# A change to a kernel

A Trainium2 kernel in Tile for eight cores. Each change is traced through the code before it is run; then its result is given, and at the end why.

## The inputs

From the reference program:

~~~python
kernel_name = 'mk_adj_resnorm_d1_adj_r2_c05e53'
_drawn_inputs = setup_float32
def setup_float32(seed: int=0):
    np.random.seed(seed)
    _w = jnp.asarray
    def _rec_inputs():
        import jax
        import jax.numpy as jnp
        _gk = jax.random.key(0)
        x = -0.0004039 + 1 * jax.random.normal(jax.random.fold_in(_gk, 1), (32, 256, 384), jnp.float32)
        _a = jax.random.bernoulli(jax.random.fold_in(_gk, 2), 0.03125, (32, 256, 256))
        _af = _a.astype(jnp.float32)
        adj = _af
        return (x, adj)
    x, adj = _rec_inputs()
    def _L0_gnn_setup():
        import jax, jax.numpy as jnp
        import numpy as np
        B, L, H = (8, 1024, 384)
        LN_EPS = 1e-12
        key = jax.random.key(0)
        ks = jax.random.split(key, 10)
        hidden_state = jax.random.normal(ks[0], (B, L, H), dtype=jnp.float32)
        adjacency = jax.random.randint(ks[1], (B, L, L), 0, 2).astype(jnp.float32)
        bound = 1.0 / np.sqrt(H)
        W_left = jax.random.normal(ks[2], (H, H), dtype=jnp.float32) * np.sqrt(2.0 / (H + H))
        b_left = jax.random.uniform(ks[3], (H,), minval=-bound, maxval=bound, dtype=jnp.float32)
        W_self = jax.random.normal(ks[4], (H, H), dtype=jnp.float32) * np.sqrt(2.0 / (H + H))
        b_self = jax.random.uniform(ks[5], (H,), minval=-bound, maxval=bound, dtype=jnp.float32)
        W_right = jax.random.normal(ks[6], (H, H), dtype=jnp.float32) * np.sqrt(2.0 / (H + H))
        b_right = jax.random.uniform(ks[7], (H,), minval=-bound, maxval=bound, dtype=jnp.float32)
        gamma = jnp.ones((H,), dtype=jnp.float32)
        beta = jnp.zeros((H,), dtype=jnp.float32)
        return {'hidden_state': hidden_state, 'adjacency': adjacency, 'W_left': W_left, 'b_left': b_left, 'W_self': W_self, 'b_self': b_self, 'W_right': W_right, 'b_right': b_right, 'gamma': gamma, 'beta': beta}
    _L0_gnn_all = _L0_gnn_setup()
    _L0_gnn_in = {k: v for k, v in _L0_gnn_all.items() if k in ('W_left', 'b_left', 'W_self', 'b_self', 'W_right', 'b_right', 'gamma', 'beta')}
    del _L0_gnn_all
    return {'x': x, 'adj': adj, 'L0_gnn_W_left': _L0_gnn_in['W_left'], 'L0_gnn_b_left': _L0_gnn_in['b_left'], 'L0_gnn_W_self': _L0_gnn_in['W_self'], 'L0_gnn_b_self': _L0_gnn_in['b_self'], 'L0_gnn_W_right': _L0_gnn_in['W_right'], 'L0_gnn_b_right': _L0_gnn_in['b_right'], 'L0_gnn_gamma': _L0_gnn_in['gamma'], 'L0_gnn_beta': _L0_gnn_in['beta']}
def setup_float32(seed=0):
    import zlib
    import numpy as np
    out = dict(_drawn_inputs(seed))
    spreads = {'L0_gnn_gamma': (1.0, 0.2), 'L0_gnn_beta': (0.0, 0.1)}
    factors = {'L0_gnn_b_self': 8.0}
    for name, (base, spread) in spreads.items():
        noise = np.random.default_rng([zlib.crc32(name.encode()), seed]).standard_normal(out[name].shape)
        drawn = base * np.exp(spread * noise) if base else spread * noise
        out[name] = jnp.asarray(drawn.astype(out[name].dtype))
    for name, factor in factors.items():
        out[name] = (out[name] * factor).astype(out[name].dtype)
    return out
def setup_inputs():
    return {k: jnp.asarray(v).astype(jnp.bfloat16) for k, v in setup_float32(0).items()}
~~~

## The kernel

This version passes the check below.

~~~python
import numpy as np
from concourse import bass, mybir
from concourse.libnrt import PhysicalAddress, get_dma_mask_from_physical, logical_to_physical_core_id
from concourse.masks import make_identity
ACT = mybir.ActivationFunctionType
ALU = mybir.AluOpType
AX = mybir.AxisListType
BF = mybir.dt.bfloat16
F32 = mybir.dt.float32
NAMES = ("left", "self", "right")
G, L, H, KT = 4, 256, 384, 3
def input_shard_spec():
    cores = ("core_a", "core_b", "hbm")
    return {"x": (cores, None, None), "adj": (cores, None, None)}
def kernel(tc, ins, outs):
    nc = tc.nc
    x, adj, out = ins["x"], ins["adj"], outs[0]
    W = [ins["L0_gnn_W_" + n] for n in NAMES]
    b = [ins["L0_gnn_b_" + n] for n in NAMES]
    scale = float(1.0 / np.sqrt(np.float32(H)))
    with (
        tc.tile_pool(name="sb", bufs=1) as sb,
        tc.tile_pool(name="tp", bufs=2, space=bass.MemoryType.PSUM) as tpp,
        tc.tile_pool(name="up", bufs=1, space=bass.MemoryType.PSUM) as upp,
        tc.tile_pool(name="pj", bufs=3, space=bass.MemoryType.PSUM) as pjp,
        tc.tile_pool(name="cx", bufs=1, space=bass.MemoryType.PSUM) as cxp,
    ):
        T = lambda shape, dt, name: sb.tile(shape, dt, name=name)
        xs = [T([128, 2, H], BF, f"x{g}") for g in range(G)]
        ads = [T([128, 2, L], BF, f"a{g}") for g in range(G)]
        ws = [T([128, KT, H], BF, f"w{j}") for j in range(3)]
        braw = T([128, 3, H], BF, "braw")
        bb = T([128, 3, H], BF, "bb")
        gam = T([128, H], BF, "gam")
        bet = T([128, H], BF, "bet")
        def load_x(g):
            nc.sync.dma_start(out=xs[g][:], in_=x[g].rearrange("(t p) d -> p t d", p=128))
        def load_a(g):
            nc.sync.dma_start(out=ads[g][:], in_=adj[g].rearrange("(t p) d -> p t d", p=128))
        nc.scalar.preload_act_table_set("natural_log_exp_and_others")
        ones = T([128, 128], BF, "ones")
        nc.vector.memset(ones[:], 1.0 / 128.0)
        ctr = T([128, 1], BF, "ctr")
        nc.vector.memset(ctr[:], -1.0 / H)
        c = [cxp.tile([128, 512], F32, name=f"c{lt}") for lt in range(2)]
        def load_w(j):
            nc.sync.dma_start(out=ws[j][:], in_=W[j].rearrange("(t p) d -> p t d", p=128))
        load_x(0)
        load_w(0)
        for j in range(3):
            nc.sync.dma_start(out=braw[:, j, :], in_=b[j][:].unsqueeze(0).broadcast_to([128, H]))
        load_w(1)
        load_w(2)
        load_a(0)
        load_x(1)
        nc.sync.dma_start(out=gam[:], in_=ins["L0_gnn_gamma"][:].unsqueeze(0).broadcast_to([128, H]))
        load_a(1)
        nc.sync.dma_start(out=bet[:], in_=ins["L0_gnn_beta"][:].unsqueeze(0).broadcast_to([128, H]))
        for g in range(2, G):
            load_x(g)
            load_a(g)
        def warm(n):
            for _ in range(n):
                nc.tensor.matmul(c[0][:, 0:128], lhsT=ones[:], rhs=ones[:], start=True, stop=True)
        ident = T([128, 128], BF, "ident")
        make_identity(nc, ident[:])
        msk = T([128, 3, 128], BF, "msk")
        nc.gpsimd.memset(msk[:], 1.0)
        nc.gpsimd.affine_select(out=msk[:, 0, :], in_=msk[:, 0, :], compare_op=ALU.is_gt, fill=0.0,
                                base=0, pattern=[[-1, 128]], channel_multiplier=1)
        nc.gpsimd.tensor_copy(msk[:, 1, :], ident[:])
        nc.gpsimd.affine_select(out=msk[:, 2, :], in_=msk[:, 2, :], compare_op=ALU.is_gt, fill=0.0,
                                base=0, pattern=[[1, 128]], channel_multiplier=-1)
        eps5 = T([128, 1], F32, "eps5")
        nc.gpsimd.memset(eps5[:], 1e-5)
        V = [T([128, 2, 3, 386], BF, f"v{g}") for g in range(G)]
        for g in range(G):
            nc.gpsimd.memset(V[g][:, :, :, 384:386], 1.0)
        bx = [T([128, 2, H], BF, f"bx{g}") for g in range(G)]
        for g in range(G):
            nc.gpsimd.tensor_tensor(out=bx[g][:], in0=xs[g][:], in1=bet[:].unsqueeze(1).broadcast_to([128, 2, H]), op=ALU.add)
        wT = [T([128, KT, H], BF, f"wt{j}") for j in range(3)]
        junk = T([128, 2, H], BF, "junk")
        bsum = T([128, 3], F32, "bsum")
        wmean = T([128, 9], F32, "wmean")
        def biases():
            for j in range(3):
                nc.scalar.activation(junk[:, j % 2, :], braw[:, j, :], ACT.Identity, accum_out=bsum[:, j:j + 1])
        def biases_apply():
            nc.vector.tensor_scalar(out=bsum[:], in0=bsum[:], scalar1=-1.0 / H, scalar2=None, op0=ALU.mult)
            for j in range(3):
                nc.vector.tensor_scalar(out=bb[:, j, :], in0=braw[:, j, :], scalar1=bsum[:, j:j + 1], scalar2=None, op0=ALU.add)
        def weight_means(j):
            ps = tpp.tile([128, KT], F32, name="psm", tag="tp")
            for dt in range(KT):
                for et in range(KT):
                    nc.tensor.matmul(ps[:, dt:dt + 1], lhsT=ws[j][:, et, dt * 128:(dt + 1) * 128], rhs=ctr[:],
                                     start=dt == 0 and et == 0, stop=et == KT - 1, skip_group_check=True)
            nc.vector.tensor_copy(wmean[:, j * KT:(j + 1) * KT], ps[:])
        cb = [ci[:].bitcast(BF) for ci in c]
        def weights(j, act):
            for dt in range(KT):
                if j == 0:
                    ps = pjp.tile([128, H], BF, name="ps", tag="pj")[:]
                elif dt < 2:
                    ps = cb[dt][:, 0:H]
                else:
                    ps = tpp.tile([128, H], BF, name="ps", tag="tp")[:]
                k = j * KT + dt
                for et in range(KT):
                    nc.tensor.transpose(ps[:, et * 128:(et + 1) * 128], ws[j][:, et, dt * 128:(dt + 1) * 128], ident[:])
                if dt in act:
                    nc.scalar.activation(wT[j][:, dt, :], ps, ACT.Identity, bias=wmean[:, k:k + 1])
                else:
                    nc.vector.tensor_scalar(out=wT[j][:, dt, :], in0=ps, scalar1=wmean[:, k:k + 1], scalar2=None, op0=ALU.add)
        res = [T([128, 2, H], BF, f"res{g}") for g in range(G)]
        recv = T([128, G, 8, 2, H], BF, "recv")
        xT = [T([128, KT, L], BF, f"xT{g}") for g in range(G)]
        dl = [T([128, 2, L], BF, f"dl{g}") for g in range(G)]
        Z = [T([128, 2], F32, f"z{g}") for g in range(G)]
        def transpose_x(g):
            ps = tpp.tile([128, KT, L], BF, name="psx", tag="tp")
            for dt in range(KT):
                for t in range(2):
                    nc.tensor.transpose(ps[:, dt, t * 128:(t + 1) * 128], xs[g][:, t, dt * 128:(dt + 1) * 128], ident[:])
            if g == 0:
                nc.scalar.copy(xT[g][:, 0], ps[:, 0])
                nc.vector.tensor_copy(xT[g][:, 1:3], ps[:, 1:3])
            else:
                nc.scalar.copy(xT[g][:], ps[:])
        def scores(g):
            u = upp.tile([128, 2, L], F32, name="u")
            for lt in range(2):
                for dt in range(KT):
                    nc.tensor.matmul(u[:, lt, :], lhsT=xT[g][:, dt, lt * 128:(lt + 1) * 128], rhs=xT[g][:, dt, :],
                                     start=dt == 0 and lt == 0, stop=dt == KT - 1, skip_group_check=True)
            return u
        nms = [T([128, 2], F32, f"nms{g}") for g in range(G)]
        p = [T([128, 2, L], BF, f"p{g}") for g in range(G)]
        def row_max(g, u):
            nmx = T([128, 2], F32, f"nmx{g}")
            nc.vector.tensor_reduce(out=nmx[:], in_=u[:], axis=AX.X, op=ALU.max, negate=True)
            nc.vector.tensor_scalar(out=nms[g][:], in0=nmx[:], scalar1=scale, scalar2=None, op0=ALU.mult)
        def exps(g, u):
            for lt in range(2):
                nc.scalar.activation(p[g][:, lt, :], u[:, lt, :], ACT.Exp, scale=scale, bias=nms[g][:, lt:lt + 1], accum_out=Z[g][:, lt:lt + 1])
        def delta(g):
            eng = nc.vector if g == 0 else nc.gpsimd
            eng.tensor_tensor(out=dl[g][:], in0=p[g][:], in1=ads[g][:], op=ALU.mult)
        def project(g, t, j, dve):
            pj = pjp.tile([128, H], F32, name="pj", tag="pj")
            for dt in range(KT):
                nc.tensor.matmul(pj[:], lhsT=xT[g][:, dt, t * 128:(t + 1) * 128], rhs=wT[j][:, dt, :],
                                 start=dt == 0, stop=dve and dt == KT - 1)
            if dve:
                nc.vector.tensor_tensor(out=V[g][:, t, j, 0:H], in0=pj[:], in1=bb[:, j, :], op=ALU.add)
            else:
                nc.tensor.matmul(pj[:], lhsT=ones[:], rhs=bb[:, j, :], start=False, stop=True)
                nc.scalar.copy(V[g][:, t, j, 0:H], pj[:])
        dd = [T([128, 2, 3, 128], BF, f"dd{g}") for g in range(G)]
        do = [T([128, 2, 128], BF, f"do{g}") for g in range(G)]
        def transpose_delta(g):
            ps = tpp.tile([128, 2, 2, 128], BF, name="psd", tag="tp")
            for mt in range(2):
                for lt in range(2):
                    nc.tensor.transpose(ps[:, mt, lt, :], dl[g][:, lt, mt * 128:(mt + 1) * 128], ident[:])
            flat = ps[:].rearrange("p a b c -> p (a b) c")
            nc.vector.tensor_tensor(out=dd[g][:], in0=flat[:, 0:4:3, :].unsqueeze(2).broadcast_to([128, 2, 3, 128]),
                                    in1=msk[:].unsqueeze(1).broadcast_to([128, 2, 3, 128]), op=ALU.mult)
            nc.scalar.copy(do[g][:], flat[:, 1:3, :])
        def aggregate(g, lt):
            terms = [(dd[g][:, lt, j, :], lt, j) for j in range(3)]
            terms.append((do[g][:, 1, :], 1, 0) if lt == 0 else (do[g][:, 0, :], 0, 2))
            for i, (lhsT, mt, j) in enumerate(terms):
                nc.tensor.matmul(c[lt][:, 0:385], lhsT=lhsT, rhs=V[g][:, mt, j, 0:385], start=i == 0, stop=i == 3)
        S2 = lambda name: [T([128, 2], F32, f"{name}{g}") for g in range(G)]
        ssq, sp, sq, v, lv, a, l2, r2, nb = (S2(k) for k in ("ssq", "sp", "sq", "v", "lv", "a", "l2", "r2", "nb"))
        mw = [T([128, 2, 2], F32, f"mw{g}") for g in range(G)]
        tt = [T([128, 2, H], BF, f"tt{g}") for g in range(G)]
        y = [T([128, 2, H], BF, f"y{g}") for g in range(G)]
        def squares(g, lt):
            nc.scalar.activation(junk[:, lt, :], c[lt][:, 0:H], ACT.Square, accum_out=ssq[g][:, lt:lt + 1])
        def norm_scale(g, s):
            for lt in range(s.start, s.stop):
                nc.vector.tensor_scalar(out=sp[g][:, lt:lt + 1], in0=Z[g][:, lt:lt + 1], scalar1=1e-10, scalar2=c[lt][:, 384:385], op0=ALU.mult, op1=ALU.add)
            nc.vector.scalar_tensor_tensor(out=sq[g][:, s], in0=sp[g][:, s], scalar=1e-12, in1=sp[g][:, s], op0=ALU.mult, op1=ALU.mult)
            nc.vector.scalar_tensor_tensor(out=v[g][:, s], in0=ssq[g][:, s], scalar=1.0 / H, in1=sq[g][:, s], op0=ALU.mult, op1=ALU.add)
            nc.scalar.activation(lv[g][:, s], v[g][:, s], ACT.Ln)
            nc.scalar.activation(a[g][:, s], lv[g][:, s], ACT.Exp, scale=-0.5)
        def norm_apply(g, lt):
            nc.vector.scalar_tensor_tensor(out=tt[g][:, lt, :], in0=c[lt][:, 0:H], scalar=a[g][:, lt:lt + 1], in1=gam[:], op0=ALU.mult, op1=ALU.mult)
        def add_x(g, s):
            eng = nc.gpsimd if g + 1 < G and s.start == 1 else nc.vector
            eng.tensor_tensor(out=tt[g][:, s], in0=tt[g][:, s], in1=bx[g][:, s], op=ALU.add)
        def relu_x(g, s):
            nc.vector.tensor_tensor(out=y[g][:, s], in0=tt[g][:, s], in1=xs[g][:, s], op=ALU.max)
        def stats(g, lt):
            st = T([128, 6], F32, f"su{g}{lt}")
            nc.vector.bn_stats(st[:], y[g][:, lt, :])
            nc.vector.bn_aggr(mw[g][:, lt, :], st[:])
        def out_scale(g, s):
            nc.scalar.activation(l2[g][:, s], mw[g][:, s, 1], ACT.Ln, bias=eps5[:])
            nc.scalar.activation(r2[g][:, s], l2[g][:, s], ACT.Exp, scale=-0.5)
        def out_apply(g, lt):
            if g + 1 < G and lt == 1:
                k = slice(lt, lt + 1)
                nc.vector.scalar_tensor_tensor(out=nb[g][:, k], in0=mw[g][:, lt, 0:1], scalar=-1.0, in1=r2[g][:, k], op0=ALU.mult, op1=ALU.mult)
                nc.scalar.activation(res[g][:, lt, :], y[g][:, lt, :], ACT.Identity, scale=r2[g][:, k], bias=nb[g][:, k])
                return
            nc.vector.tensor_scalar(out=res[g][:, lt, :], in0=y[g][:, lt, :], scalar1=mw[g][:, lt, 0:1], scalar2=r2[g][:, lt:lt + 1],
                                    op0=ALU.subtract, op1=ALU.mult)
        pieces = [(g, 0, 2) for g in range(G - 1)] + [(G - 1, 0, 1), (G - 1, 1, 2)]
        ov = out.rearrange("(r g) (t p) d -> g p r t d", g=G, t=2)
        def gather(i):
            g, lo, hi = pieces[i]
            for arm in tc.SwitchCoreId([mybir.EngineType.Pool, mybir.EngineType.SP]):
                r = arm.logical % 8
                base = (arm.logical - r) % 128
                phys = lambda k: logical_to_physical_core_id(base + k, arm.node_id_4 & 1, trn_type="TRN2")
                dst = phys(0)
                free = [get_dma_mask_from_physical(phys(k), dst) for k in range(8)]
                if r == 0:
                    if i == 0:
                        cc.wait_entry_barrier(synchronizes=[recv[:]])
                    nc.sync.dma_start(out=ov[g][:, 0, lo:hi], in_=res[g][:, lo:hi])
                    cc.wait_inc(cc.sems[i], sum(bin(free[k]).count("1") for k in range(1, 8)), acquire=[recv[:, g, 1:8, lo:hi]])
                    for t in range(lo, hi):
                        nc.sync.dma_start(out=ov[g][:, 1:8, t], in_=recv[:, g, 1:8, t])
                else:
                    assert phys(r) == arm.pa.phys % 128
                    pa = PhysicalAddress.from_phys(dst)
                    cc.remote_dma(recv[:, g, r, lo:hi].rearrange("p t d -> p (t d)"), res[g][:, lo:hi].rearrange("p t d -> p (t d)"),
                                  remote_sem=cc.sems[i], pid=pa.pnc, routing_id=pa.rid, dma_engine_mask=free[r])
        s01, e0, e1 = slice(0, 2), slice(0, 1), slice(1, 2)
        with (tc.collective(replica_groups=[list(range(8))], shared_outs=[recv[:]], sems=len(pieces)) as cc,
              tc.manual_schedule(engines={mybir.EngineType.PE, mybir.EngineType.Activation, mybir.EngineType.DVE, mybir.EngineType.Pool})):
            warm(22)
            transpose_x(0)
            weight_means(0)
            weights(0, ())
            u = scores(0)
            biases()
            weight_means(1)
            biases_apply()
            weights(1, (0, 1))
            project(0, 0, 0, True)
            weight_means(2)
            weights(2, (0, 1))
            project(0, 1, 0, True)
            row_max(0, u)
            exps(0, u)
            project(0, 0, 1, True)
            project(0, 1, 1, True)
            delta(0)
            transpose_x(1)
            project(0, 0, 2, False)
            transpose_delta(0)
            project(0, 1, 2, True)
            u = scores(1)
            transpose_x(2)
            row_max(1, u)
            aggregate(0, 0)
            squares(0, 0)
            exps(1, u)
            aggregate(0, 1)
            delta(1)
            for g in range(1, G):
                h, more = g - 1, g + 1 < G
                squares(h, 1)
                norm_scale(h, s01)
                if more:
                    u = scores(g + 1)
                    row_max(g + 1, u)
                norm_apply(h, 1)
                norm_apply(h, 0)
                add_x(h, e1)
                project(g, 0, 0, False)
                if more:
                    exps(g + 1, u)
                project(g, 0, 1, True)
                add_x(h, e0)
                project(g, 0, 2, False)
                transpose_delta(g)
                if g + 2 < G:
                    transpose_x(g + 2)
                relu_x(h, e0)
                relu_x(h, e1)
                stats(h, 0)
                project(g, 1, 0, False)
                project(g, 1, 1, True)
                stats(h, 1)
                project(g, 1, 2, False)
                if more:
                    delta(g + 1)
                out_scale(h, s01)
                out_apply(h, 0)
                out_apply(h, 1)
                gather(h)
                aggregate(g, 0)
                squares(g, 0)
                aggregate(g, 1)
            h = G - 1
            norm_scale(h, e0)
            squares(h, 1)
            norm_apply(h, 0)
            norm_scale(h, e1)
            add_x(h, e0)
            relu_x(h, e0)
            stats(h, 0)
            out_scale(h, e0)
            norm_apply(h, 1)
            add_x(h, e1)
            out_apply(h, 0)
            gather(h)
            relu_x(h, e1)
            stats(h, 1)
            out_scale(h, e1)
            out_apply(h, 1)
            gather(h + 1)
~~~

## The check

Each version is built for the chip and then run in the instruction-level simulator with its race detector on. The run must end, and the outputs must be finite and agree with the reference within bounds. A version can fail by a data race, a semaphore race, a deadlock, NaN or inf, wrong values, a read of memory that it has not written, or a refusal by the build. The simulator fills memory that was never written with NaN and refuses most reads of bytes that still belong to an earlier tile. Tile gives a tile its slot at its first write; tiles of one tag take their slots in the order in which the code first writes them, while other ready work may be reordered; a deadlock over slots is found when the kernel is built.

## Change 1, to the kernel above

~~~diff
--- before.py
+++ after.py
@@ -87,9 +87,9 @@
             for j in range(3):
                 nc.scalar.activation(junk[:, j % 2, :], braw[:, j, :], ACT.Identity, accum_out=bsum[:, j:j + 1])
         def biases_apply():
-            nc.vector.tensor_scalar(out=bsum[:], in0=bsum[:], scalar1=-1.0 / H, scalar2=None, op0=ALU.mult)
+            nc.gpsimd.tensor_scalar(out=bsum[:], in0=bsum[:], scalar1=-1.0 / H, scalar2=None, op0=ALU.mult)
             for j in range(3):
-                nc.vector.tensor_scalar(out=bb[:, j, :], in0=braw[:, j, :], scalar1=bsum[:, j:j + 1], scalar2=None, op0=ALU.add)
+                nc.gpsimd.tensor_scalar(out=bb[:, j, :], in0=braw[:, j, :], scalar1=bsum[:, j:j + 1], scalar2=None, op0=ALU.add)
         def weight_means(j):
             ps = tpp.tile([128, KT], F32, name="psm", tag="tp")
             for dt in range(KT):
@@ -135,12 +135,13 @@
                     nc.tensor.matmul(u[:, lt, :], lhsT=xT[g][:, dt, lt * 128:(lt + 1) * 128], rhs=xT[g][:, dt, :],
                                      start=dt == 0 and lt == 0, stop=dt == KT - 1, skip_group_check=True)
             return u
+        nmx = [T([128, 2], F32, f"nmx{g}") for g in range(G)]
         nms = [T([128, 2], F32, f"nms{g}") for g in range(G)]
         p = [T([128, 2, L], BF, f"p{g}") for g in range(G)]
         def row_max(g, u):
-            nmx = T([128, 2], F32, f"nmx{g}")
-            nc.vector.tensor_reduce(out=nmx[:], in_=u[:], axis=AX.X, op=ALU.max, negate=True)
-            nc.vector.tensor_scalar(out=nms[g][:], in0=nmx[:], scalar1=scale, scalar2=None, op0=ALU.mult)
+            nc.vector.tensor_reduce(out=nmx[g][:], in_=u[:], axis=AX.X, op=ALU.max, negate=True)
+        def scale_max(g):
+            nc.vector.tensor_scalar(out=nms[g][:], in0=nmx[g][:], scalar1=scale, scalar2=None, op0=ALU.mult)
         def exps(g, u):
             for lt in range(2):
                 nc.scalar.activation(p[g][:, lt, :], u[:, lt, :], ACT.Exp, scale=scale, bias=nms[g][:, lt:lt + 1], accum_out=Z[g][:, lt:lt + 1])
@@ -174,17 +175,22 @@
             for i, (lhsT, mt, j) in enumerate(terms):
                 nc.tensor.matmul(c[lt][:, 0:385], lhsT=lhsT, rhs=V[g][:, mt, j, 0:385], start=i == 0, stop=i == 3)
         S2 = lambda name: [T([128, 2], F32, f"{name}{g}") for g in range(G)]
-        ssq, sp, sq, v, lv, a, l2, r2, nb = (S2(k) for k in ("ssq", "sp", "sq", "v", "lv", "a", "l2", "r2", "nb"))
+        ssq, sp, sq, v, lv, a, l2, r2, nb = (S2(k) for k in ("ssq", "sp", "sq", "vr", "lv", "a", "l2", "r2", "nb"))
         mw = [T([128, 2, 2], F32, f"mw{g}") for g in range(G)]
         tt = [T([128, 2, H], BF, f"tt{g}") for g in range(G)]
         y = [T([128, 2, H], BF, f"y{g}") for g in range(G)]
-        def squares(g, lt):
+        def squares(g, lt, dve=False):
+            if dve:
+                nc.vector.scalar_tensor_tensor(out=junk[:, lt, :], in0=c[lt][:, 0:H], scalar=1.0, in1=c[lt][:, 0:H],
+                                               op0=ALU.mult, op1=ALU.mult, accum_out=ssq[g][:, lt:lt + 1])
+                return
             nc.scalar.activation(junk[:, lt, :], c[lt][:, 0:H], ACT.Square, accum_out=ssq[g][:, lt:lt + 1])
-        def norm_scale(g, s):
-            for lt in range(s.start, s.stop):
-                nc.vector.tensor_scalar(out=sp[g][:, lt:lt + 1], in0=Z[g][:, lt:lt + 1], scalar1=1e-10, scalar2=c[lt][:, 384:385], op0=ALU.mult, op1=ALU.add)
+        def row_sum(g, lt):
+            nc.vector.tensor_scalar(out=sp[g][:, lt:lt + 1], in0=Z[g][:, lt:lt + 1], scalar1=1e-10, scalar2=c[lt][:, 384:385], op0=ALU.mult, op1=ALU.add)
+        def norm_var(g, s):
             nc.vector.scalar_tensor_tensor(out=sq[g][:, s], in0=sp[g][:, s], scalar=1e-12, in1=sp[g][:, s], op0=ALU.mult, op1=ALU.mult)
             nc.vector.scalar_tensor_tensor(out=v[g][:, s], in0=ssq[g][:, s], scalar=1.0 / H, in1=sq[g][:, s], op0=ALU.mult, op1=ALU.add)
+        def norm_scale(g, s):
             nc.scalar.activation(lv[g][:, s], v[g][:, s], ACT.Ln)
             nc.scalar.activation(a[g][:, s], lv[g][:, s], ACT.Exp, scale=-0.5)
         def norm_apply(g, lt):
@@ -194,25 +200,20 @@
             eng.tensor_tensor(out=tt[g][:, s], in0=tt[g][:, s], in1=bx[g][:, s], op=ALU.add)
         def relu_x(g, s):
             nc.vector.tensor_tensor(out=y[g][:, s], in0=tt[g][:, s], in1=xs[g][:, s], op=ALU.max)
+        st = [T([128, 2, 6], F32, f"st{g}") for g in range(G)]
         def stats(g, lt):
-            st = T([128, 6], F32, f"su{g}{lt}")
-            nc.vector.bn_stats(st[:], y[g][:, lt, :])
-            nc.vector.bn_aggr(mw[g][:, lt, :], st[:])
+            nc.vector.bn_stats(st[g][:, lt, :], y[g][:, lt, :])
+        def aggr(g, lt):
+            nc.vector.bn_aggr(mw[g][:, lt, :], st[g][:, lt, :])
         def out_scale(g, s):
             nc.scalar.activation(l2[g][:, s], mw[g][:, s, 1], ACT.Ln, bias=eps5[:])
             nc.scalar.activation(r2[g][:, s], l2[g][:, s], ACT.Exp, scale=-0.5)
         def out_apply(g, lt):
-            if g + 1 < G and lt == 1:
-                k = slice(lt, lt + 1)
-                nc.vector.scalar_tensor_tensor(out=nb[g][:, k], in0=mw[g][:, lt, 0:1], scalar=-1.0, in1=r2[g][:, k], op0=ALU.mult, op1=ALU.mult)
-                nc.scalar.activation(res[g][:, lt, :], y[g][:, lt, :], ACT.Identity, scale=r2[g][:, k], bias=nb[g][:, k])
-                return
             nc.vector.tensor_scalar(out=res[g][:, lt, :], in0=y[g][:, lt, :], scalar1=mw[g][:, lt, 0:1], scalar2=r2[g][:, lt:lt + 1],
                                     op0=ALU.subtract, op1=ALU.mult)
-        pieces = [(g, 0, 2) for g in range(G - 1)] + [(G - 1, 0, 1), (G - 1, 1, 2)]
+        pieces = [(g, 0, 2, 0, 128) for g in range(G - 1)] + [(G - 1, 0, 1, 0, 128), (G - 1, 1, 2, 0, 64), (G - 1, 1, 2, 64, 128)]
         ov = out.rearrange("(r g) (t p) d -> g p r t d", g=G, t=2)
-        def gather(i):
-            g, lo, hi = pieces[i]
+        def gather(*which):
             for arm in tc.SwitchCoreId([mybir.EngineType.Pool, mybir.EngineType.SP]):
                 r = arm.logical % 8
                 base = (arm.logical - r) % 128
@@ -220,17 +221,22 @@
                 dst = phys(0)
                 free = [get_dma_mask_from_physical(phys(k), dst) for k in range(8)]
                 if r == 0:
-                    if i == 0:
+                    if which[0] == 0:
                         cc.wait_entry_barrier(synchronizes=[recv[:]])
+                    g, lo, hi = pieces[which[0]][:3]
                     nc.sync.dma_start(out=ov[g][:, 0, lo:hi], in_=res[g][:, lo:hi])
-                    cc.wait_inc(cc.sems[i], sum(bin(free[k]).count("1") for k in range(1, 8)), acquire=[recv[:, g, 1:8, lo:hi]])
-                    for t in range(lo, hi):
-                        nc.sync.dma_start(out=ov[g][:, 1:8, t], in_=recv[:, g, 1:8, t])
                 else:
                     assert phys(r) == arm.pa.phys % 128
                     pa = PhysicalAddress.from_phys(dst)
-                    cc.remote_dma(recv[:, g, r, lo:hi].rearrange("p t d -> p (t d)"), res[g][:, lo:hi].rearrange("p t d -> p (t d)"),
-                                  remote_sem=cc.sems[i], pid=pa.pnc, routing_id=pa.rid, dma_engine_mask=free[r])
+                for i in which:
+                    g, lo, hi, p0, p1 = pieces[i]
+                    if r == 0:
+                        cc.wait_inc(cc.sems[i], sum(bin(free[k]).count("1") for k in range(1, 8)), acquire=[recv[p0:p1, g, 1:8, lo:hi]])
+                        for t in range(lo, hi):
+                            nc.sync.dma_start(out=ov[g][p0:p1, 1:8, t], in_=recv[p0:p1, g, 1:8, t])
+                    else:
+                        cc.remote_dma(recv[p0:p1, g, r, lo:hi].rearrange("p t d -> p (t d)"), res[g][p0:p1, lo:hi].rearrange("p t d -> p (t d)"),
+                                      remote_sem=cc.sems[i], pid=pa.pnc, routing_id=pa.rid, dma_engine_mask=free[r])
         s01, e0, e1 = slice(0, 2), slice(0, 1), slice(1, 2)
         with (tc.collective(replica_groups=[list(range(8))], shared_outs=[recv[:]], sems=len(pieces)) as cc,
               tc.manual_schedule(engines={mybir.EngineType.PE, mybir.EngineType.Activation, mybir.EngineType.DVE, mybir.EngineType.Pool})):
@@ -240,38 +246,46 @@
             weights(0, ())
             u = scores(0)
             biases()
+            biases_apply()
             weight_means(1)
-            biases_apply()
             weights(1, (0, 1))
+            weight_means(2)
             project(0, 0, 0, True)
-            weight_means(2)
+            row_max(0, u)
             weights(2, (0, 1))
             project(0, 1, 0, True)
-            row_max(0, u)
+            scale_max(0)
             exps(0, u)
             project(0, 0, 1, True)
             project(0, 1, 1, True)
+            transpose_x(1)
             delta(0)
-            transpose_x(1)
-            project(0, 0, 2, False)
+            project(0, 0, 2, True)
+            project(0, 1, 2, True)
             transpose_delta(0)
-            project(0, 1, 2, True)
             u = scores(1)
             transpose_x(2)
             row_max(1, u)
+            scale_max(1)
+            exps(1, u)
             aggregate(0, 0)
+            row_sum(0, 0)
             squares(0, 0)
-            exps(1, u)
             aggregate(0, 1)
             delta(1)
             for g in range(1, G):
                 h, more = g - 1, g + 1 < G
+                row_sum(h, 1)
                 squares(h, 1)
+                if more:
+                    u = scores(g + 1)
+                norm_var(h, s01)
                 norm_scale(h, s01)
                 if more:
-                    u = scores(g + 1)
                     row_max(g + 1, u)
                 norm_apply(h, 1)
+                if more:
+                    scale_max(g + 1)
                 norm_apply(h, 0)
                 add_x(h, e1)
                 project(g, 0, 0, False)
@@ -287,33 +301,51 @@
                 relu_x(h, e1)
                 stats(h, 0)
                 project(g, 1, 0, False)
-                project(g, 1, 1, True)
                 stats(h, 1)
-                project(g, 1, 2, False)
-                if more:
+                aggr(h, 0)
+                aggr(h, 1)
+                if more:
+                    project(g, 1, 1, True)
+                    project(g, 1, 2, False)
                     delta(g + 1)
-                out_scale(h, s01)
-                out_apply(h, 0)
-                out_apply(h, 1)
-                gather(h)
-                aggregate(g, 0)
-                squares(g, 0)
-                aggregate(g, 1)
+                    out_scale(h, s01)
+                    aggregate(g, 0)
+                    row_sum(g, 0)
+                    squares(g, 0)
+                    out_apply(h, 0)
+                    out_apply(h, 1)
+                    gather(h)
+                    aggregate(g, 1)
+            out_scale(h, s01)
             h = G - 1
+            aggregate(h, 0)
+            out_apply(h - 1, 0)
+            out_apply(h - 1, 1)
+            gather(h - 1)
+            row_sum(h, 0)
+            squares(h, 0)
+            norm_var(h, e0)
             norm_scale(h, e0)
-            squares(h, 1)
+            project(h, 1, 1, True)
             norm_apply(h, 0)
-            norm_scale(h, e1)
+            project(h, 1, 2, False)
             add_x(h, e0)
             relu_x(h, e0)
+            aggregate(h, 1)
             stats(h, 0)
+            aggr(h, 0)
+            row_sum(h, 1)
+            squares(h, 1)
             out_scale(h, e0)
+            norm_var(h, e1)
+            out_apply(h, 0)
+            gather(h)
+            norm_scale(h, e1)
             norm_apply(h, 1)
             add_x(h, e1)
-            out_apply(h, 0)
-            gather(h)
             relu_x(h, e1)
             stats(h, 1)
+            aggr(h, 1)
             out_scale(h, e1)
             out_apply(h, 1)
-            gather(h + 1)
+            gather(h + 1, h + 2)
~~~

### Trace

1. Hunks in order.
- `biases_apply` moves from DVE to Pool: `bsum`, `bb`, `braw`, all SBUF.
- `row_max` is split into `row_max` and `scale_max`; `nmx` becomes a list under the same names.
- S2 name "v" becomes "vr".
- `squares` gains a `dve` branch reading `c[lt]` twice.
- `norm_scale` is split into `row_sum`, `norm_var` and `norm_scale`.
- `stats` is split into `stats` and `aggr`, with `st{g}` of [128, 2, 6].
- `out_apply` loses its ACT branch, so `nb` is unused.
- `pieces` becomes six 5-tuples, and `gather` takes several indices with partition ranges on `recv` and `res`.
- The prologue, loop and tail calls are reordered.

2. Pool biases. `nc.gpsimd.tensor_scalar(out=bsum[:], ...)` and the three `bb[:, j, :]` writes touch only SBUF, so the PSUM ban on Pool is not met. `biases()` on ACT writes `bsum[:, j:j + 1]` for j = 0, 1, 2 first. The scale by -1.0 / H runs once and the pointer scalars are read after it. Each Pool core reads the partitions it wrote itself, so the Trainium skill's warning about consecutive Pool instructions (GPSIMD Engine Reference), which concerns partitions written by a different core, does not bite. Could Pool be stuck ahead of this work? `bx[g]` waits on `xs` and `bet` loads, which depend on no compute. That costs time only. `bb` is first read in `project(0, 0, 0, True)`, after `biases_apply()` in the text.

3. Row maxima. `scale_max(0)` precedes `exps(0, u)`; `scale_max(1)` precedes `exps(1, u)`; for g = 1 and g = 2, `scale_max(g + 1)` stands between `row_max(g + 1, u)` and `exps(g + 1, u)`. Each `nms[g]` is therefore written before ACT reads it as a bias. At g = 3 `more` is False and neither side runs.

4. Names. S2("vr") no longer shares names with `V` tiles v0..v3; it adds four tiles of 8 bytes. S2("a") still shares a0..a3 with `ads`, on bufs=1. Can `a[g]` take the slot while `ads[g]` is still needed? The last reader of `ads[g]` is `delta(g)`. `delta(0)` and `delta(1)` precede the loop, and `delta(2)` and `delta(3)` run in trips g = 1 and 2. `norm_scale(g)` writes `a[g]` later than each: for 1 in trip g = 2, for 2 in trip g = 3, for 3 in the tail. No wait points forward. `nb` has no reader or writer left, so nothing reads it unwritten.

5. The `dve` branch of `squares` gives `in0=c[lt][:, 0:H]` and `in1=c[lt][:, 0:H]`, two PSUM tensor inputs, which the Trainium skill says VectorE must not take (PSUM — Partial Sum Buffer): the second reads as zeros. Is it reached? The calls are `squares(0, 0)`, `squares(h, 1)` in the loop, `squares(g, 0)`, and `squares(h, 0)` and `squares(h, 1)` in the tail. None passes `dve`, so the default False takes the ACT path every time and the branch is dead code.

6. Norm chain.
- h = 0: `row_sum(0, 0)` and `squares(0, 0)` run before the loop, `row_sum(0, 1)` and `squares(0, 1)` open trip g = 1, then `norm_var(0, s01)`, then `norm_scale`. Both columns of `sp` and `ssq` are full.
- h = 1: column 0 comes from trip g = 1 through `row_sum(g, 0)`, column 1 from the top of trip 2. h = 2 is alike.
- h = 3: the tail writes column 0, then `norm_var(h, e0)`, `norm_scale(h, e0)`; column 1 follows `aggregate(h, 1)`, then `norm_var(h, e1)`, `norm_scale(h, e1)`.

`sp` and `ssq` columns are never read before their writes. `row_sum` on DVE and `squares` on ACT both read one `c` bank; same-bank accesses by two engines are serialised in Tile, so they cannot collide.

7. Aggregates. `aggregate(g, 0)` needs V[g][:, 0, 0..2] and V[g][:, 1, 0]. At g = 3 the loop ends with `project(3, 1, 0, False)` done but not (1, 1) and (1, 2). Does the tail's `aggregate(h, 0)` read a missing block? Its fourth term is `(do[g][:, 1, :], 1, 0)`, j = 0, which is written. `aggregate(h, 1)` reads V[3][:, 1, 0..2] and V[3][:, 0, 2]; `project(h, 1, 1, True)` and `project(h, 1, 2, False)` stand before it. For g = 0, both projections with j = 2 precede `aggregate(0, 0)`. Overwriting `c[0]` by `aggregate(3, 0)` comes after `norm_apply(2, 0)`, and `c[1]` after `norm_apply(2, 1)`.

8. PSUM slots. Before the loop the `tp` order is now psx0, psm0, psm1, weights(1) dt 2, psm2, weights(2) dt 2, psx1, psd0, psx2 with 2 slots. Every one of these tiles is evacuated inside its own helper, before the tile two places later is written. `weight_means(2)` writes `wmean` 6..8 before `weights(2, (0, 1))`. The `u` tag has one slot: `exps(0)` precedes `scores(1)`, `exps(1)` precedes `scores(2)` at g = 1, and `exps(2)` in trip 1 precedes `scores(3)` in trip 2. The `pj` tiles are likewise drained in `project` and, for `weights(0, ())`, in `weights`. Every slot wait points backward in the text, and the four listed engines are manually scheduled, so no cycle forms.

9. Output stage. `stats(h, 0)`, `stats(h, 1)`, `aggr(h, 0)`, `aggr(h, 1)` precede `out_scale(h, s01)` for h = 0, 1; for h = 2 the `out_scale` after the loop still sees h = 2. In the tail, `aggr(h, 0)` precedes `out_scale(h, e0)` and `aggr(h, 1)` precedes `out_scale(h, e1)`. `out_apply(h - 1, ...)` then writes `res[2]` before `gather(h - 1)`, index 2. The subtract-then-multiply form equals the dropped scale-and-bias form, so values stay.

10. Gather indices. Pieces: 0..2 are (g, 0, 2, 0, 128), 3 is (3, 0, 1, 0, 128), 4 is (3, 1, 2, 0, 64), 5 is (3, 1, 2, 64, 128). The calls are 0, 1, 2, 3 and (4, 5), so all six run once and `sems=len(pieces)` gives six. In (4, 5) the core with r = 0 stores `res[3][:, 1:2]` once for all 128 partitions, and `recv` in two halves; the halves are disjoint and cover `ov[3]` at t = 1. The entry barrier still runs, since `which[0] == 0` in the first call.

11. Gather counts. Each piece waits on its own `cc.sems[i]` for the bits of `free[k]`, k = 1..7. Pieces 4 and 5 therefore do not fill each other's count, the hazard the Trainium skill names for two DMAs on one semaphore (DMA: Bandwidth & Descriptors). Could a 64-partition transfer post fewer increments than the mask has bits? The body of `cc.remote_dma` is not printed. The target is the popcount of the same mask passed as `dma_engine_mask=free[r]`, and nothing printed ties that count to the partition span. `acquire=[recv[p0:p1, g, 1:8, lo:hi]]` covers exactly the bytes the following store reads.

12. Weighing. No printed line shows a missing writer, a forward slot wait, an illegal live operand or a shared count. The riskiest new access is the store from `recv[p0:p1, g, 1:8, t]` after a half-partition remote write; its own semaphore and matching `acquire` close it. The remaining doubt is how the unprinted remote transfer treats 64 partitions. The forecast is a pass.

Verdict before the run: it passes the check (chance of passing: 85 in 100).

### Result

The version passed the check.

## Why change 1 passed

A near version deadlocked:

~~~text
concourse.bass_interp.DeadlockException: Deadlock detected!
Tile v3_233 (needed by I-2884, InstTensorScalarPtr from kernel.py::192) is waiting for a slot of tag 'v3' (without tag= or offset=, a tile's tag is its name) of pool 'sb' (bufs=1); all of that tag's slots are held by v3_162.
If the tiles on a line above must be live at the same time, raise bufs= for their tag or give some of them another tag.
Core 0, ins I-2885, InstActivation from kernel.py::194 deadlocked waiting for instruction I-2884, InstTensorScalarPtr from kernel.py::192 to complete in instruction I-2885
[cut]
~~~

From that version to this one:

~~~diff
--- before.py
+++ after.py
@@ -176,5 +176,5 @@
                 nc.tensor.matmul(c[lt][:, 0:385], lhsT=lhsT, rhs=V[g][:, mt, j, 0:385], start=i == 0, stop=i == 3)
         S2 = lambda name: [T([128, 2], F32, f"{name}{g}") for g in range(G)]
-        ssq, sp, sq, v, lv, a, l2, r2, nb = (S2(k) for k in ("ssq", "sp", "sq", "v", "lv", "a", "l2", "r2", "nb"))
+        ssq, sp, sq, v, lv, a, l2, r2, nb = (S2(k) for k in ("ssq", "sp", "sq", "vr", "lv", "a", "l2", "r2", "nb"))
         mw = [T([128, 2, 2], F32, f"mw{g}") for g in range(G)]
         tt = [T([128, 2, H], BF, f"tt{g}") for g in range(G)]
~~~

The place that could most easily break is the slot of SBUF tag `v3`. `V = [T([128, 2, 3, 386], BF, f"v{g}") ...]` names its tiles v0 to v3 in pool `sb`, bufs=1. The rule comes from the message: without `tag=` or `offset=`, a tile's tag is its name. In the near version `S2("v")` uses those same names.

The tail now issues `norm_var(h, e0)`, which writes `v[3]`, before `project(h, 1, 1, True)`, `project(h, 1, 2, False)` and `aggregate(h, 1)`, all of which still use `V[3]`. The message says `v3_233`, needed by I-2884, waits while `v3_162` holds the slot. Counted from the hunk headers, line 192 (I-2884) is the `scalar_tensor_tensor` into `v[g]`, and line 194 (I-2885) is the `Ln` that reads it. `V[3]` cannot be released before `aggregate(h, 1)`, and that needs the DVE add of `project(h, 1, 1, True)`, which stands behind I-2884 in DVE's manual order.

`"vr"` gives the variance its own slots, so its write no longer waits for `V[3]`. In the starting kernel the shared name was harmless because `norm_scale(h, e0)` came after `aggregate(g, 1)` of the last trip. The remaining shared name, `a0` to `a3`, holds because `delta(3)`, the last reader of `ads[3]`, is in trip g = 2, before `norm_scale(3)` writes `a[3]`.

On a chip. No chip run of this version is shown, and a pass in the simulator leaves that open.

The trace in hindsight. Step 4 decided it: it noticed that `S2("vr")` "no longer shares names with `V` tiles" and checked the remaining `a` names correctly. It did not test what the old name would have done with `norm_var(h, e0)` moved ahead of `aggregate(h, 1)`; step 7 listed those late `V[3]` accesses without joining the two. Step 12 called the half-partition store the riskiest new access, while the near run broke on the `v3` slot, which `"vr"` clears in this version.

Step 11 rested on the unprinted body of `cc.remote_dma`; the pass settles, for the simulator only, that two 64-partition pieces meet their announced counts. The two-PSUM-input branch of step 5 is in the passing version but is not called.

To carry over. When a change moves the first write of a small tile ahead of work that still uses a large tile, in a bufs=1 pool where tags default to names, compare the generated names (`f"v{g}"` against `S2("v")`) and check that the older tile's last reader is issued before the newer tile's first write.
